# A change to a kernel

A Trainium2 kernel in Tile. Each change is traced through the code before it is run; then its result is given, and at the end why.

## The inputs

The reference program's inputs, by name, type and shape:

~~~text
x: float32 [4, 56, 56, 96]
L0_conv_norm_w: float32 [96]
L0_conv_norm_b: float32 [96]
L0_conv_in_w: float32 [384, 96]
L0_conv_out_w: float32 [96, 192]
L0_conv_ssm_dtw: float32 [4, 192, 12]
L0_conv_ssm_dtb: float32 [4, 192]
L0_conv_ssm_xw: float32 [4, 44, 192]
L0_conv_ssm_Alog: float32 [4, 192, 16]
L0_conv_ssm_D: float32 [4, 192]
L0_conv_dir_w: float32 [4]
L0_conv_norm2_w: float32 [96]
L0_conv_norm2_b: float32 [96]
L0_conv_ffn_w1: float32 [384, 96]
L0_conv_ffn_b1: float32 [384]
L0_conv_ffn_w2: float32 [96, 384]
L0_conv_ffn_b2: float32 [96]
L1_conv_dw_w: float32 [96, 1, 3, 3]
L1_conv_dw_b: float32 [96]
L1_conv_bn1_g: float32 [96]
L1_conv_bn1_b: float32 [96]
L1_conv_bn1_m: float32 [96]
L1_conv_bn1_v: float32 [96]
L1_conv_pw_w: float32 [96, 96]
L1_conv_pw_b: float32 [96]
L1_conv_bn2_g: float32 [96]
L1_conv_bn2_b: float32 [96]
L1_conv_bn2_m: float32 [96]
L1_conv_bn2_v: float32 [96]
L1_conv_ln_g: float32 [96]
L1_conv_ln_b: float32 [96]
L1_conv_in_proj_w: float32 [384, 96]
L1_conv_conv_w: float32 [192, 1, 3, 3]
L1_conv_conv_b: float32 [192]
L1_conv_x_proj_w: float32 [4, 38, 192]
L1_conv_dt_w: float32 [4, 192, 6]
L1_conv_dt_b: float32 [4, 192]
L1_conv_A_logs: float32 [768, 16]
L1_conv_Ds: float32 [768]
L1_conv_out_norm_g: float32 [192]
L1_conv_out_norm_b: float32 [192]
L1_conv_out_proj_w: float32 [96, 192]
L1_conv_fus_w: float32 [96, 192]
L1_conv_fus_b: float32 [96]
L1_conv_fus_ln_g: float32 [96]
L1_conv_fus_ln_b: float32 [96]
L2_attn_Wqkv: float32 [96, 288]
L2_attn_bqkv: float32 [288]
L2_attn_Wff: float32 [96, 96]
L2_attn_bff: float32 [96]
L2_ffn_W1: float32 [384, 96]
L2_ffn_b1: float32 [384]
L2_ffn_W2: float32 [96, 384]
L2_ffn_b2: float32 [96]
L3_attn_Wqkv: float32 [96, 288]
L3_attn_bqkv: float32 [288]
L3_attn_Wff: float32 [96, 96]
L3_attn_bff: float32 [96]
L3_ffn_W1: float32 [384, 96]
L3_ffn_b1: float32 [384]
L3_ffn_W2: float32 [96, 384]
L3_ffn_b2: float32 [96]
~~~

## The kernel

This version passes the check below. Parts that the changes do not touch are left out, as marked.

~~~python
from contextlib import ExitStack
from itertools import chain, cycle
import numpy as np
import concourse.bass as bass
import concourse.tile as tile
from concourse import mybir
from concourse._compat import with_exitstack
from concourse.masks import make_identity
F32 = mybir.dt.float32
F16 = mybir.dt.float16
BF16 = mybir.dt.bfloat16
F8 = mybir.dt.float8e5
AF = mybir.ActivationFunctionType
ALU = mybir.AluOpType
AX = mybir.AxisListType
NB = 4
HS = 56
L = HS * HS
C = 96
DI = 192
NS = 16
NE = 2
NG = 3
NQ = 4
NT = 112
CW = 448
CR = CW // HS
NCW = L // CW
CS = 448
TOKENS = slice(1, CS + 1)
NCS = L // CS
RANK = (12, 6)
NW, LATE_NW = 13, 20
NWIN = 3
OWN = (3, 4)
OWN_TAIL = (3,)
SPARE = (1.2, 3.0)
ACT_LIMIT, PE_LIMIT = 4.3, 6.0
SOFTPLUS = 2
BANKS, LATE_BANKS = 2, 4
DEPTH, LATE_DEPTH = 3, 6
ORDER = (((0, 0), (0, 1), (1, 0), (1, 1)), ((0, 1), (1, 0), (1, 1), (0, 0)))
WD = NE * 128 + NE * C + NE + NE * NQ * NG
class Cols:
    def __init__(self, rows):
        self.rows, self.parts, self.at, self.n = rows, [], {}, 0
    def add(self, name, a):
        a = np.asarray(a)
        a = a.reshape(a.shape[0], -1)
        if a.shape[0] < self.rows:
            a = np.concatenate([a, np.zeros((self.rows - a.shape[0], a.shape[1]), a.dtype)], 0)
        self.at[name] = (self.n, a.shape[1])
        self.parts.append(a)
        self.n += a.shape[1]
    def array(self):
        return np.ascontiguousarray(np.concatenate(self.parts, 1))
def _in_blocks(w):
    u, z = w[..., :DI], w[..., DI:]
    return np.concatenate([u[..., :128], z[..., :128], u[..., 128:], z[..., 128:]], -1)
def lay_out(i):
    i = {k: np.asarray(v) for k, v in i.items()}
    c96, c128, w96, w128, q96, q128 = Cols(C), Cols(128), Cols(C), Cols(128), Cols(C), Cols(128)
    p0, p1 = "L0_conv_", "L1_conv_"
    for n in ("norm_w", "norm_b", "norm2_w", "norm2_b", "ffn_b2"):
        c96.add("0" + n, i[p0 + n][:, None])
    for n in (
        "dw_b bn1_g bn1_b bn1_m bn1_v pw_b bn2_g bn2_b bn2_m bn2_v ln_g ln_b fus_b fus_ln_g fus_ln_b"
    ).split():
        c96.add("1" + n, i[p1 + n][:, None])
    c96.add("1dw_w", i[p1 + "dw_w"].reshape(C, 9))
    for l in "23":
        c96.add(l + "bq", i[f"L{l}_attn_bqkv"][:C, None])
# ... lines 73 to 75 left out
    scan = (
        (i[p0 + "ssm_xw"], i[p0 + "ssm_dtw"], i[p0 + "ssm_dtb"], i[p0 + "ssm_Alog"], i[p0 + "ssm_D"]),
        (
            i[p1 + "x_proj_w"],
            i[p1 + "dt_w"],
            i[p1 + "dt_b"],
            i[p1 + "A_logs"].reshape(4, DI, NS),
            i[p1 + "Ds"].reshape(4, DI),
        ),
    )
    wd = np.zeros((2, 4, 128, WD), np.float32)
    for l, (xw, dw, db, al, dd) in enumerate(scan):
        r = RANK[l]
        for k in range(4):
# ... lines 90 to 95 left out
            wt[32 : 32 + r] = dw[k].T
            bias = np.zeros((128, NE), np.float32)
            bias[:C] = db[k].reshape(NE, C).T
            a = al[k].reshape(NE, NG, 32, 4, NQ).transpose(3, 2, 0, 4, 1).reshape(128, -1)
            wd[l, k] = np.concatenate([m.reshape(128, -1), wt, bias, a], 1)
        c128.add(f"{l}D", dd.T.reshape(NE, C, 4).swapaxes(0, 1))
    c128.add("0dir", np.broadcast_to(i[p0 + "dir_w"], (128, 4)))
    c128.add("0b1", i[p0 + "ffn_b1"].reshape(3, 128).T)
    for n, v in (
        ("1conv_b", i[p1 + "conv_b"][:, None]),
        ("1conv_w", i[p1 + "conv_w"].reshape(DI, 9)),
        ("1g", i[p1 + "out_norm_g"][:, None]),
        ("1b", i[p1 + "out_norm_b"][:, None]),
    ):
        c128.add(n + "a", v[:128])
        c128.add(n + "b", v[128:])
    w96.add("0in", _in_blocks(i[p0 + "in_w"].T))
    w96.add("1in", _in_blocks(i[p1 + "in_proj_w"].T))
    w96.add("0w1", i[p0 + "ffn_w1"].T)
    w96.add("1pw", i[p1 + "pw_w"])
    f = i[p1 + "fus_w"].T
    w96.add("1fa", f[:C])
    w96.add("1fb", f[C:])
    w96.add("1out", i[p1 + "out_proj_w"])
    w = i[p0 + "out_w"].T
    w128.add("0outa", w[:128])
# ... lines 122 to 131 left out
    arrays.update({k: v.array() for k, v in cols.items()})
    return arrays, {k: v.at for k, v in cols.items()}
class Net:
    def __init__(self, ctx, tc, aps, at, out):
        self.tc, self.nc, self.aps, self.at, self.out = tc, tc.nc, aps, at, out
        pool = lambda name, **kw: ctx.enter_context(tc.tile_pool(name=name, **kw))
        self.const = pool("const", bufs=1)
        self.big = pool("big", bufs=1)
        self.psum = pool("psum", bufs=1, space=bass.MemoryType.PSUM)
        self.dram = pool("dram", bufs=1, space=bass.MemoryType.DRAM)
        self.nw, self.depth, self.banks, self.ring = NW, DEPTH, BANKS, None
# ... lines 143 to 146 left out
        self.held, self.lend, self.live, self.g = 0, 0, [], {}
        self.backlog, self.limit, self.paced = [0.0, 0.0], ACT_LIMIT, False
        self.U = [self.big.tile([C, L], F32, name=f"U{e}") for e in range(NE)]
        self.Y = [self.big.tile([C, L], F32, name=f"Y{e}") for e in range(NE)]
        self.wp = pool("work", bufs=2)
        self.scan_pool = ExitStack()
        self.sp = self.scan_pool.enter_context(tc.tile_pool(name="scan", bufs=2))
        self.pool = pool
        d = lambda name, *shape: [self.dram.tile(list(shape), F32, name=f"{name}{i}") for i in range(NB)]
        self.xd, self.xrd = d("x", C, L), d("xr", C, L)
        self.ud, self.zd, self.yd, self.md = d("u", DI, L), d("z", DI, L), d("y", DI, L), d("m", DI, L)
    def late(self):
        self.scan_pool.close()
        self.wp = self.pool("late", bufs=2)
        self.nw, self.depth, self.banks = LATE_NW, LATE_DEPTH, LATE_BANKS
        tags = (("ps", BANKS), ("da0", 1), ("da1", 1), ("da2", 1), ("pp", 1), ("b", 1), ("y", 1))
        self.ring = cycle([t for t in tags for _ in range(t[1])])
    def ps(self):
        tag, bufs = next(self.ring) if self.ring else ("ps", BANKS)
        return self.psum.tile([128, 512], F32, tag=tag, name=tag, bufs=bufs)
    def w(self, rows=128):
        return self.wp.tile([128, CW], F32, tag="w", name="w", bufs=self.nw)[:rows]
    def par(self, group, name):
        a, n = self.at[group][name]
        return self.tiles[group][:, a : a + n]
    def fold(self, name, w, g=None):
        nc = self.nc
        n = w.shape[1]
        o = self.const.tile([C, n], F32, name=name)
        if g is not None:
            nc.vector.tensor_scalar_mul(o, w, g)
            w = o
        ps = self.ps()
        nc.tensor.matmul(ps[:C, :n], self.avg96, w, start=True, stop=True)
        nc.vector.tensor_tensor(o, w, ps[:C, :n], ALU.subtract)
        return o
    def fold_bias(self, name, w, b, extra=None):
        nc = self.nc
        o = self.const.tile([128, 3], F32, name=name)
        ps = self.ps()
        for m in range(3):
            nc.tensor.matmul(ps[:, m : m + 1], w[:, 128 * m : 128 * m + 128], b, start=True, stop=True)
        if extra is None:
            nc.vector.tensor_copy(o, ps[:, :3])
        else:
            nc.vector.tensor_tensor(o, ps[:, :3], extra, ALU.add)
        return o
    def small(self, name, rows, cols, *terms):
        nc = self.nc
        o = self.const.tile([rows, cols], F32, name=name)
        ps = self.ps()
        for i, (a, b) in enumerate(terms):
            nc.tensor.matmul(ps[:rows, :cols], a, b, start=i == 0, stop=i == len(terms) - 1)
        nc.vector.tensor_copy(o, ps[:rows, :cols])
        return o
    def setup(self):
        nc, tc, const = self.nc, self.tc, self.const
        par = self.par
        self.tiles = {}
        for g in ("c96", "c128", "w128"):
            t = const.tile(list(self.aps[g].shape), F32, name=g)
            nc.scalar.dma_start(t, self.aps[g])
            self.tiles[g] = t
        self.qkv = const.tile([C + 1, 2, 3 * C], F32, name="qkv")
        for n in range(2):
            nc.scalar.dma_start(self.qkv[C : C + 1, n, :], self.aps["bqkv"][n : n + 1, :])
        self.ident = const.tile([128, 128], F32, name="ident")
        make_identity(nc, self.ident)
        self.four = const.tile([128, 32], F32, name="four")
        nc.vector.tensor_reduce(self.four, self.ident.rearrange("p (s d) -> p d s", s=4), AX.X, ALU.add)
        self.avg96 = const.tile([C, C], F32, name="avg96")
        nc.vector.memset(self.avg96, 1.0 / C)
        self.cen96 = const.tile([C, C], F32, name="cen96")
        nc.vector.tensor_tensor(self.cen96, self.ident[:C, :C], self.avg96, ALU.subtract)
        self.avg192 = const.tile([128, 1], F32, name="avg192")
        nc.vector.memset(self.avg192, 1.0 / DI)
        self.neg192 = const.tile([128, 128], F32, name="neg192")
        nc.vector.memset(self.neg192, -1.0 / DI)
        self.cen192 = const.tile([128, 128], F32, name="cen192")
        nc.vector.tensor_tensor(self.cen192, self.ident, self.neg192, ALU.add)
        self.power = const.tile([128, 4], F32, name="power")
        nc.vector.memset(self.power, -0.5)
        self.eps = {}
        for e in (1e-5, 1e-6):
            self.eps[e] = const.tile([128, 1], F32, name=f"eps{int(1e6 * e + 0.5)}")
            nc.vector.memset(self.eps[e], e)
        self.mask = const.tile([C, 6, 16], F32, name="mask")
# ... lines 234 to 242 left out
        w = const.tile([128, 4], F32, name="wts")
        m = const.tile([128, 1], F32, name="wmax")
# ... lines 245 to 251 left out
        self.cscale = const.tile([128, 4], F32, name="cscale")
# ... lines 253 to 255 left out
        for l in range(2):
            dv = par("c128", f"{l}D")[:C].rearrange("p (e k) -> p e k", e=NE)
            s = const.tile([C, NE], F32, name=f"dsum{l}")
            if l == 0:
                dw = const.tile([C, NE, 4], F32, name="dw")
# ... lines 261 to 263 left out
            g = const.tile([C, NE, C], F32, name=f"skip{l}")
# ... lines 265 to 268 left out
        for n, bias in (("bn1", "1dw_b"), ("bn2", "1pw_b")):
            s = const.tile([C, 1], F32, name=n + "s")
            t = const.tile([C, 1], F32, name=n + "t")
# ... lines 272 to 279 left out
        self.w1q = const.tile([C, 2, 3, 128], F8, name="w1q")
        self.w2q = const.tile([128, 2, 3, C], F8, name="w2q")
        self.b1q = const.tile([128, 2, 3], F32, name="b1q")
        self.b2q = const.tile([C, 2], F32, name="b2q")
        with tc.tile_pool(name="stage", bufs=1) as st:
            self.sel = const.tile([128, NQ, 128], BF16, name="sel")
            parts = st.tile([128, 128], F32, name="parts")
# ... lines 287 to 293 left out
            t = st.tile([C, 2, 3, 128], F32, name="q96")
            nc.scalar.dma_start(t.rearrange("p l m f -> p (l m f)"), self.aps["q96"])
            nc.vector.tensor_copy(self.w1q, t, saturate=False)
            t = st.tile([128, 2, 3, C], F32, name="q128")
            nc.scalar.dma_start(t.rearrange("p l m f -> p (l m f)"), self.aps["q128"])
            nc.vector.tensor_copy(self.w2q, t, saturate=False)
            for n, l in enumerate("23"):
                t = st.tile([128, 3], F8, name="b1s")
                nc.vector.tensor_copy(t, par("c128", l + "b1"), saturate=False)
                nc.vector.tensor_copy(self.b1q[:, n, :], t)
                t = st.tile([C, 1], F8, name="b2s")
                nc.vector.tensor_copy(t, par("c96", l + "b2"), saturate=False)
                nc.vector.tensor_copy(self.b2q[:, n : n + 1], t)
            t = st.tile(list(self.aps["w96"].shape), F32, name="w96")
# ... lines 308 to 320 left out
            self.wff = const.tile([C, 2, C], F32, name="wff")
            self.wqt = const.tile([C, 2, C], F32, name="wqt")
            for n, l in enumerate("23"):
                f = st.tile([C, 3 * C], F32, name="qkvf")
# ... lines 325 to 333 left out
            t = st.tile([C, C], F32, name="pws")
# ... lines 335 to 340 left out
            for n, s in (("a", slice(0, 128)), ("b", slice(128, DI))):
                rows = s.stop - s.start
                y = self.small("wy" + n, rows, C, (out[:, s], par("w96", "1fb")))
                for l, p in ((self.wyg, "1g"), (self.wyb, "1b")):
                    t = const.tile([rows, C], F32, name="w" + p + n)
                    nc.vector.tensor_scalar_mul(t, y, par("c128", p + n)[:rows])
                    l.append(t)
    def in_order(self, a, orient, lo, n):
        a = a.rearrange("p (h w) -> p w h" if orient else "p (h w) -> p h w", w=HS)
        return a[:, lo // HS : (lo + n) // HS, :]
    def pp(self):
        return self.psum.tile([128, 512], F32, tag="pp", name="pp", bufs=1)[:, :CS]
    def project_step(self, ch, e):
        if e == 0:
            ch.ps = self.pp()
        self.nc.tensor.matmul(
            ch.ps.rearrange("p (a b) -> p a b", b=HS), ch.par.wx[:, e],
            self.in_order(self.U[e], ch.orient, ch.c * CS, CS), start=e == 0, stop=e == NE - 1,
        )
    def parameters(self, ch):
        nc, sp = self.nc, self.sp
        if ch.step == 0:
            self.p = p = Step()
            wd = sp.tile([128, WD], F32, name="wd")
# ... lines 365 to 371 left out
            p.na = sp.tile([128, NE, NQ, NG], F32, name="na")
            p.carry = sp.tile([128, NE, NQ, NG], F32, name="carry")
        ch.par = self.p
    def inputs(self, ch):
        if ch.first:
            assert (ch.l, ch.i) in self.ready
            for n in range(NCS)[:: -1 if ch.rev else 1]:
                a = slice(n * CS, (n + 1) * CS)
                for e in range(NE):
                    self.nc.sync.dma_start(self.U[e][:, a], self.ud[ch.i][C * e : C * e + C, a])
    def rows(self, ch):
        nc, sp, p = self.nc, self.sp, ch.par
        if ch.step == 0:
            na = p.na.rearrange("p e q g -> p (e q g)")
            nc.scalar.activation(na, p.alog, AF.Exp)
            nc.scalar.mul(na, na, -1.0)
        ch.cf = sp.tile([128, CS], F32, name="cf")
        if ch.l == 0:
            nc.scalar.activation(ch.cf, ch.ps, AF.Copy, scale=self.cscale[:, ch.k : ch.k + 1])
        else:
            nc.scalar.copy(ch.cf, ch.ps)
    def step_sizes(self, ch):
        nc = self.nc
        ch.cd = self.dram.tile([2 * NS, CS], F32, tag="cd", name="cd", bufs=3)
        nc.sync.dma_start(ch.cd, ch.cf[: 2 * NS])
        ch.pd = [self.step_size(ch, 0, self.pp())]
    def step_size(self, ch, e, ps):
        rows = slice(32, 32 + RANK[ch.l])
        self.nc.tensor.matmul(ps[:C], ch.par.wt[rows, C * e : C * e + C], ch.cf[rows], start=True, stop=True)
        return ps[:C]
    def step_size_ahead(self, ch):
        if self.held < BANKS:
            ch.pd.append(self.step_size(ch, 1, self.ps()[:, :CS]))
    def softplus(self, ch):
        for e in range(NE):
            if e == len(ch.pd):
                ch.pd.append(self.step_size(ch, e, self.pp()))
            dt = self.sp.tile([C, CS], F32, name="dtc")
            self.nc.scalar.activation(dt, ch.pd[e], AF.Softplus, bias=ch.par.dtb[:, e : e + 1])
            ch.dtc.append(dt)
    def times_u(self, ch, e):
        du = self.sp.tile([C, CS], F32, name="duc")
        self.nc.gpsimd.tensor_tensor(
            du.rearrange("p (a b) -> p a b", b=HS),
            ch.dtc[e].rearrange("p (a b) -> p a b", b=HS),
            self.in_order(self.U[e], ch.orient, ch.c * CS, CS),
            ALU.mult,
        )
        ch.duc.append(du)
    def park(self, l, t):
        d = self.dram.tile([C, CS], F32, tag="dd", name="dd", bufs=8)
        self.nc.sync.dma_start(d, t)
        l.append(d)
    def spread(self, l, d, name):
        t = self.sp.tile([128, NG, CS], F32, name=name)
        for s in range(4):
            self.nc.sync.dma_start(t[32 * s : 32 * s + 32], d.rearrange("(g d) t -> d g t", d=32))
        l.append(t)
    def fetch(self, ch, q):
        t = self.sp.tile([128, 2, CS], F32, name="cb", bufs=6)
        rows = ch.cd.rearrange("(k n) t -> n k t", k=2)
        for s in range(4):
            self.nc.sync.dma_start(t[32 * s : 32 * s + 32], rows[q + 4 * s].partition_broadcast(32))
        ch.cb.append(t)
    def prepare(self, ch, follow, r):
        if r == 0:
            self.spread(ch.du, ch.dud[1], "du")
            self.spread(ch.dt, ch.dtd[1], "dt")
            self.fetch(ch, 3)
        if follow is None:
            return
        if r == 0:
            self.rows(follow)
        elif r == 1:
            self.step_sizes(follow)
            self.split(follow, 0)
        elif r == 2:
            self.softplus(follow)
            self.split(follow, 1)
        elif r == 3:
            self.times_u(follow, 0)
            for e in range(NE):
                self.park(follow.dtd, follow.dtc[e])
        elif r == 4:
            self.times_u(follow, 1)
            self.park(follow.dud, follow.duc[0])
            self.spread(follow.dt, follow.dtd[0], "dt")
        elif r == 5:
            self.park(follow.dud, follow.duc[1])
            self.spread(follow.du, follow.dud[0], "du")
        if r > 4:
            self.fetch(follow, r - 5)
    def prepare_ahead(self, far, r):
        if far is not None:
            if r == 2:
                self.parameters(far)
            elif r == 5:
                self.inputs(far)
            elif r > 5:
                self.project_step(far, r - 6)
    def spread_b(self, ch, q):
        ps = self.psum.tile([128, 512], F32, tag="b", name="b", bufs=1)[:, :CS]
        self.nc.tensor.matmul(ps, self.sel[:, q], self.upper(ch.cf), start=True, stop=True)
        return ps
    def upper(self, x):
        return x.bitcast(BF16).rearrange("p (t h) -> p t h", h=2)[:, :, 1]
    def split(self, ch, n):
        x = ch.cf[64 + 32 * n :]
        self.nc.gpsimd.tensor_tensor(x, x, self.upper(x), ALU.subtract)
    def scans(self):
        nc, sp = self.nc, self.sp
        chunks = []
        for l in range(2):
            for i in range(NB):
                for n, (orient, rev) in enumerate(ORDER[l]):
                    for step in range(NCS):
                        ch = Step()
                        ch.l, ch.i, ch.orient, ch.rev, ch.step = l, i, orient, rev, step
                        ch.k = 2 * orient + rev if l == 0 else orient + 2 * rev
                        ch.c = NCS - 1 - step if rev else step
                        ch.n, ch.first = n, n == 0 and step == 0
                        ch.skip = n == 0
                        ch.last = n == 3 and step == NCS - 1
                        for n_ in ("dt", "du", "cb", "dtc", "duc", "dtd", "dud"):
                            setattr(ch, n_, [])
                        chunks.append(ch)
        first, second = chunks[:2]
        self.held = 0
        self.parameters(first)
        self.inputs(first)
        self.project_step(first, 0)
        self.project_step(first, 1)
        for r in range(8):
            self.prepare(Step(), first, r) if r else self.rows(first)
        self.parameters(second)
        self.project_step(second, 0)
        self.project_step(second, 1)
        rounds = [(ch, e, q) for ch in chunks for e in range(NE) for q in range(NQ)]
        nexts = dict(zip(chunks, chunks[1:]))
        afters = dict(zip(chunks, chunks[2:]))
        da = [self.psum.tile([128, 512], F32, name=f"da{g}")[:, : CS + 2] for g in range(NG)]
        for t in da:
            nc.vector.memset(t, 0.0)
        def decay(n, g):
            ch, e, q = rounds[n]
            nc.scalar.activation(da[g][:, TOKENS], ch.dt[e][:, g], AF.Exp, scale=ch.par.na[:, e, q, g : g + 1])
        def begin(n):
            ch, e, q = rounds[n]
            b = self.spread_b(ch, q)
            v = sp.tile([128, NG, CS + 2], F32, name="v", bufs=3)
            ahead = NQ * e + q not in (OWN_TAIL if ch.l and ch.i else OWN)
            if ahead:
                nc.gpsimd.tensor_tensor(v[:, 2, TOKENS], ch.du[e][:, 2], ch.cb[q][:, 1], ALU.mult)
            if ch.step:
                at = CS + 1 if ch.rev else 0
                nc.scalar.copy(v[:, :, at : at + 1], ch.par.carry[:, e, q].unsqueeze(2))
            return b, v, ahead
        nxt = begin(0)
        for g in range(NG):
            decay(0, g)
        late = []
        for n, (ch, e, q) in enumerate(rounds):
            r = NQ * e + q
            c = 1 if ch.step else 0
            way = slice(CS + c, 0, -1) if ch.rev else slice(1 - c, CS + 1)
            end = 1 if ch.rev else CS
            b, v, ahead = nxt
            for g in range(2 if ahead else 3):
                nc.vector.tensor_tensor(v[:, g, TOKENS], ch.du[e][:, g], b, ALU.mult)
            more = n + 1 < len(rounds)
            if more:
                nxt = begin(n + 1)
            ended = None
            if len(late) == 2:
                ended = late.pop(0)
                self.add_up(*ended)
            self.prepare(ch, nexts.get(ch), r)
            self.half_round()
            self.spend((0.6, 0, 3.8, 0, 0, 0, 0, 0)[r], (0, 1.3, 0, 0, 0, 0, 1.3, 1.3)[r] + 1.3 * (r % NQ == 2))
            self.limit = ACT_LIMIT if r >= SOFTPLUS else 0.5 + 0.95 * 2 * (SOFTPLUS - r)
            yield "C", n, r
            self.prepare_ahead(afters.get(ch), r)
            for g in range(NG):
                if g == 2:
                    self.half_round()
                    if ended and ended[2] == NQ - 1:
                        self.spend(0.6, 0)
                        self.keep_sums(*ended[:3])
                    if r < SOFTPLUS:
                        self.limit -= 0.95
                    yield "F", n, r
                    if r == 1 and ch in nexts:
                        self.step_size_ahead(nexts[ch])
                nc.vector.tensor_tensor_scan(
                    v[:, g, way], da[g][:, way], v[:, g, way], 0.0, ALU.mult, ALU.add
                )
                if g == 2 and ch.step < NCS - 1:
                    nc.scalar.copy(ch.par.carry[:, e, q].unsqueeze(2), v[:, :, end : end + 1])
                if more:
                    decay(n + 1, g)
            hc = sp.tile([128, NG, CS], F32, name="hc")
            nc.gpsimd.tensor_tensor(hc, v[:, :, TOKENS], ch.cb[q][:, 0].unsqueeze(1).to_broadcast([128, NG, CS]), ALU.mult)
            late.append((ch, e, q, hc))
        for ended in late:
            self.add_up(*ended)
        self.keep_sums(ch, e, q)
        yield "C", len(rounds), 0
    def add_up(self, ch, e, q, hc):
        nc = self.nc
        if q == 0:
            self.y = self.psum.tile([128, 512], F32, tag="y", name="y", bufs=1)[:, :CS]
            o = self.y[:C].rearrange("p (a b) -> p a b", b=HS)
            a, w = (self.U[e], self.skip[ch.l][:, e]) if ch.skip else (self.Y[e], self.ident[:C, :C])
            nc.tensor.matmul(o, w, self.in_order(a, ch.orient, ch.c * CS, CS), start=True, stop=False)
        for n, g in enumerate((0, 1, 2, 2)):
            nc.tensor.matmul(
                self.y[32 * n : 32 * n + 32], self.four, hc[:, g], start=n == 3, stop=n == 3 or q == NQ - 1,
            )
    def keep_sums(self, ch, e, q):
        y = self.in_order(self.Y[e], ch.orient, ch.c * CS, CS)
        self.nc.scalar.copy(y, self.y[:C].rearrange("p (a b) -> p a b", b=HS))
        if ch.n < 3:
            return
        s = slice(ch.c * CS, (ch.c + 1) * CS) if ch.orient == 0 else slice(0, L)
        if ch.orient == 0 or ch.last:
            self.nc.sync.dma_start(self.yd[ch.i][C * e : C * e + C, s], self.Y[e][:, s])
        if e == NE - 1:
            self.kept = (ch.l, ch.i, ch.step + 1)
    def factor(self, *x):
        xc = self.ps()[:C, :CW]
        for n, t in enumerate(x):
            self.nc.tensor.matmul(xc, self.cen96, t, start=n == 0, stop=n == len(x) - 1)
        return xc
    def squares(self, xc):
        sq = self.w(xc.shape[0])
        self.nc.scalar.activation(sq, xc, AF.Square)
        return sq
    def spread_factor(self, eps, *terms):
        nc = self.nc
        ps = self.ps()
        blocks = [slice(q * NT, (q + 1) * NT) for q in range(4)]
        for q, b in enumerate(blocks):
            for n, (sq, avg) in enumerate(terms):
                nc.tensor.matmul(ps[:NT, q : q + 1], sq[:, b], avg, start=n == 0, stop=n == len(terms) - 1)
        yield "F0 a.3"
        rs = self.wp.tile([NT, 4], F32, name="rs", bufs=6)
        nc.scalar.activation(rs, ps[:NT, :4], AF.Identity, bias=self.eps[eps][:NT])
        nc.gpsimd.tensor_tensor(rs, rs, self.power[:NT], ALU.pow)
        yield "C1 p2.4"
        ps = self.ps()[:C, :CW]
        for q, b in enumerate(blocks):
            nc.tensor.matmul(
                ps[:, b], rs[:, q : q + 1].to_broadcast([NT, C]), self.ident[:NT, :NT], start=True, stop=True
            )
        return ps
    def normed(self, eps, x, held, out=None):
        xc = self.factor(x)
        yield "F0 a.5"
        sq = self.squares(xc)
        yield "C1 p1"
        f = yield from self.spread_factor(eps, (sq, self.avg96[:, :1]))
        yield f"C{held}"
        out = self.w(C) if out is None else out
        self.nc.vector.tensor_tensor(out, x, f, ALU.mult)
        return out
    def project(self, l, i, xr, s):
        nc = self.nc
        b = self.in_b[l]
        d = (self.ud, self.md)[l][i]
        yield "C2 p2.6"
        ps = []
        for m in (1, 2):
            ps.append(self.ps()[:, :CW])
            nc.tensor.matmul(ps[-1], self.in_w[l][:, 128 * m : 128 * m + 128], xr, start=True, stop=True)
        yield "C1 a3.8"
        t = [self.w(), self.w()]
        nc.scalar.activation(t[0], ps[0], AF.Silu, bias=b[:, 1:2])
        nc.scalar.activation(t[1][64:], ps[1][64:], AF.Silu, bias=b[64:, 2:3])
        yield "F1 a.6 p1.3"
        nc.scalar.activation(t[1][:64], ps[1][:64], AF.Identity, bias=b[:64, 2:3])
        p = self.ps()[:, :CW]
        nc.tensor.matmul(p, self.in_w[l][:, :128], xr, start=True, stop=True)
        yield "F0 a.6"
        nc.sync.dma_start(self.zd[i][:128, s], t[0])
        nc.sync.dma_start(self.zd[i][128:, s], t[1][64:])
        nc.sync.dma_start(d[128:, s], t[1][:64])
        t = self.w()
        nc.scalar.activation(t, p, AF.Identity, bias=b[:, 0:1])
        yield "C0"
        nc.sync.dma_start(d[:128, s], t)
    def get(self, d, rows, s):
        t = self.w(rows)
        self.nc.sync.dma_start(t, d[:, s])
        return t
    def diagonals(self, *weights):
        t = self.wp.tile([128, 9, 192], F32, name="dg", bufs=1)
        out, n = [], 0
        for w in weights:
            p = w.shape[0]
            d = t[:p, :, n : n + p]
            for tap in range(9):
                self.nc.gpsimd.tensor_scalar_mul(d[:, tap], self.ident[:p, :p], w[:, tap : tap + 1])
                yield "F0"
            out.append(d)
            n += p
        return out
    def conv(self, diag, win, lo, *parts):
        taps = [4, 0, 1, 2, 3, 5, 6, 7, 8]
        for n, tap in enumerate(taps):
            dy, dx = tap // 3 - 1, tap % 3 - 1
            x0, x1 = max(0, -dx), min(HS, HS - dx)
            for ps, r0, rows in parts:
# ... lines 684 to 688 left out
                )
            if n % 2 and n < 8:
                yield ("F1 p2.2", "C1 p2.2")[n // 2 % 2]
    def window(self, d, rows, c):
        lo, hi = max(0, CR * c - 1), min(HS, CR * c + CR + 1)
        t = self.wp.tile([128, CR + 2, HS], F32, name="win", bufs=NWIN)[:rows]
        self.nc.sync.dma_start(
            t[:, : hi - lo].rearrange("p a b -> p (a b)"), d[:, lo * HS : hi * HS]
        )
        return t, lo
    def overlap(self, part, n, depth=9, ready=lambda c: True):
        live, c = [], 0
        while live or c < n:
            if self.slot == "C" and c < n and len(self.live) < min(depth, self.depth) and ready(c):
                live.append([part(c), "C0", 0])
                self.live.append(live[-1])
                c += 1
            for g in list(live):
                place, *times = g[1].split()
                new = int(place[1:])
                times = {t[0]: float(t[1:]) for t in times}
                act, pe = times.get("a", 0.0), times.get("p", 0.0)
                fits = sum(h[2] for h in self.live) - g[2] + new <= self.banks - self.lend
                if place[0] == self.slot and fits and self.room(act, pe):
                    self.spend(act, pe)
                    g[1], g[2] = next(g[0], None), new
                    if g[1] is None:
                        live.remove(g)
                        self.live.remove(g)
            self.held = sum(h[2] for h in self.live)
            yield
    def spend(self, act, pe):
        self.backlog = [a + b for a, b in zip(self.backlog, (act, pe))]
    def half_round(self):
        self.backlog = [max(0.0, a - b) for a, b in zip(self.backlog, SPARE)]
    def room(self, act, pe):
        a, p = self.backlog
        return not self.paced or (act == 0 or a + act <= self.limit) and (pe == 0 or p + pe <= PE_LIMIT)
    def load(self, i):
        nc = self.nc
        def part(c):
# ... lines 730 to 735 left out
            for q in range(4):
                nc.tensor.transpose(ps[:, q * NT : (q + 1) * NT], t[:, q, :], self.ident[:NT, :NT])
            yield "F0 a.5"
            x = self.w(C)
            nc.scalar.copy(x, ps)
            yield "C1 p1.3"
            nc.sync.dma_start(self.xd[i][:, s], x)
            xr = yield from self.normed(1e-6, x, 0)
# ... lines 744 to 746 left out
    def middle(self, i):
# ... lines 748 to 750 left out
        def part(c):
            s = slice(c * CW, (c + 1) * CW)
            d, z = self.yd[i], self.zd[i]
            ya, yb, za, zb = self.get(d[:128], 128, s), self.get(d[128:], 64, s), self.get(z[:128], 128, s), self.get(z[128:], 64, s)
            x = self.get(self.xd[i], C, s)
            yield "C0"
            yield "C0"
# ... lines 758 to 760 left out
            ps = self.ps()[:C, :CW]
            nc.tensor.matmul(ps, par("w128", "0outa"), ya, start=True, stop=False)
            nc.tensor.matmul(ps, par("w128", "0outb")[:64], yb, start=False, stop=True)
            yield "C1 p1.3"
            nc.vector.tensor_tensor(x, x, ps, ALU.add)
            xr = yield from self.normed(1e-6, x, 1)
            g, ps = [], [self.ps()[:, :CW]]
            nc.tensor.matmul(ps[0], self.w1[:, :128], xr, start=True, stop=True)
            yield "C0 a3.2"
            g.append(self.w())
            nc.scalar.activation(g[0], ps[0], AF.Gelu, bias=self.b1[:, :1])
            yield "C2 p2.6"
            for m in (1, 2):
                ps.append(self.ps()[:, :CW])
                nc.tensor.matmul(ps[m], self.w1[:, m * 128 : (m + 1) * 128], xr, start=True, stop=True)
            yield "C0 a3.8"
            for m in (1, 2):
                g.append(self.w())
                nc.scalar.activation(g[m], ps[m], AF.Gelu, bias=self.b1[:, m : m + 1])
            yield "C1 p3.9"
            ps = self.ps()[:C, :CW]
            for m in range(3):
                nc.tensor.matmul(ps, w2[:, m, :], g[m], start=m == 0, stop=m == 2)
            yield "C1 p1.3"
            nc.vector.scalar_tensor_tensor(x, ps, par("c96", "0ffn_b2"), x, ALU.add, ALU.add)
            nc.sync.dma_start(self.xd[i][:, s], x)
# ... lines 787 to 792 left out
        def convolve(c):
# ... lines 794 to 799 left out
            yield from self.conv(dga, wa, lo, (ps, c * CR, CR))
            yield "C0 a3.2"
            t = self.w()
            nc.scalar.activation(t, ps, AF.Silu, bias=par("c128", "1conv_ba"))
            yield "C1 p2.2"
            ps = self.ps()
            o = [ps[64 * h : 64 * h + 64, : CW // 2] for h in range(2)]
            yield from self.conv(dgb, wb, lo, *[(o[h], c * CR + h * CR // 2, CR // 2) for h in range(2)])
            nc.sync.dma_start(self.ud[i][:128, s], t)
            yield "C0 a3.4"
            t = self.w(64)
            for h in range(2):
                nc.scalar.activation(
                    t[:, h * CW // 2 : (h + 1) * CW // 2], o[h], AF.Silu, bias=par("c128", "1conv_bb")[:64]
                )
            yield "C0"
# ... lines 816 to 818 left out
    def run(self, part):
        got = []
        def whole(_):
            yield "C1"
            got.append((yield from part))
        yield from self.overlap(whole, 1)
        return got[0]
    def fuse(self, i):
# ... lines 827 to 831 left out
        def part(c):
            s = slice(c * CW, (c + 1) * CW)
            d, z = self.yd[i], self.zd[i]
            za, zb = self.get(z[:128], 128, s), self.get(z[128:], 64, s)
            win, lo = self.window(self.xd[i], C, c)
            yield "C0"
            yield "C1 p2.2"
            ps = self.ps()[:C, :CW]
            yield from self.conv(dgx, win, lo, (ps, c * CR, CR))
            ya, yb = self.get(d[:128], 128, s), self.get(d[128:], 64, s)
            yield "F0 a.7"
            fo = self.w(C)
            nc.scalar.activation(fo, ps, AF.Relu, bias=self.bn1[1], scale=self.bn1[0])
            yield "C1 p3.9"
            ps = self.ps()[:C, :CW]
            nc.tensor.matmul(ps, self.wc, fo, start=True, stop=False)
            nc.tensor.matmul(ps, self.wyb[0], za, start=False, stop=False)
            nc.tensor.matmul(ps, self.wyb[1], zb, start=False, stop=True)
            yield "F0 a.6"
            nc.scalar.activation(fo, ps, AF.Identity, bias=self.bf)
            yield "C1 p2.6"
            pa = self.ps()[:, :CW]
            nc.tensor.matmul(pa, self.cen192, ya, start=True, stop=False)
            nc.tensor.matmul(pa, self.neg192[:64], yb, start=False, stop=True)
            yield "F1 a.5"
            sa = self.squares(pa)
            yield "C1 p2.6"
            nc.vector.tensor_tensor(za, za, pa, ALU.mult)
            pb = self.ps()[:64, :CW]
            nc.tensor.matmul(pb, self.neg192[:, :64], ya, start=True, stop=False)
            nc.tensor.matmul(pb, self.cen192[:64, :64], yb, start=False, stop=True)
            yield "F1 a.5"
            nc.scalar.activation(yb, pb, AF.Square)
            yield "C1 p1.5"
            nc.vector.tensor_tensor(zb, zb, pb, ALU.mult)
            f = yield from self.spread_factor(1e-5, (sa, self.avg192), (yb, self.avg192[:64]))
            yield "F0 a.5"
            rs = self.w(C)
            nc.scalar.copy(rs, f)
            yield "C1 p2.6"
            ps = self.ps()[:C, :CW]
            nc.tensor.matmul(ps, self.wyg[0], za, start=True, stop=False)
            nc.tensor.matmul(ps, self.wyg[1], zb, start=False, stop=True)
            yield "C1 p2.6"
            nc.vector.tensor_tensor(rs, rs, ps, ALU.mult)
            xc = self.factor(fo, rs)
            yield "F0 a1.1"
            sq = self.squares(xc)
            nc.scalar.activation(fo, xc, AF.Copy, scale=par("c96", "1fus_ln_g"))
            yield "C1 p1"
            f = yield from self.spread_factor(1e-5, (sq, self.avg96[:, :1]))
            yield "C1"
# ... lines 884 to 887 left out
            nc.gpsimd.tensor_tensor(x, fo, win[:, r : r + CR].rearrange("p a b -> p (a b)"), ALU.add)
            yield "F0 a.5"
            nc.scalar.activation(x, x, AF.Identity, bias=par("c96", "1fus_ln_b"))
            yield "C1 p1.3"
            nc.sync.dma_start(self.md[i][:C, s], x)
            yield from self.gram(0, i, c, x, s)
        yield from self.overlap(part, NCW, ready=lambda c: self.kept >= (1, i, c + 1))
    def attend(self, i):
        nc = self.nc
        par = self.par
        for n in range(2):
            wq, bq = yield from self.run(self.attention(n, self.g.pop(i)))
            def ffn(c):
                s = slice(c * CW, (c + 1) * CW)
                d = self.md[i][:C]
                x, xr = self.get(d, C, s), self.get(self.xrd[i], C, s)
                yield "C0"
                yield "C1 p1.3"
                ps = self.ps()[:C, :CW]
                nc.tensor.matmul(ps, wq, xr, start=True, stop=True)
                yield "C1 p1.3"
                nc.vector.scalar_tensor_tensor(x, ps, bq, x, ALU.add, ALU.add)
                xc = self.factor(x)
                yield "F0 a1.1"
                sq = self.squares(xc)
                xs = self.w(C)
                nc.scalar.copy(xs, xc)
                yield "C1 p1"
                f = yield from self.spread_factor(1e-5, (sq, self.avg96[:, :1]))
                yield "C1 p.6"
                xq = self.wp.tile([C, CW], F8, name="xq", bufs=self.depth)
                nc.vector.tensor_tensor(xq, xs, f, ALU.mult, saturate=False)
                h = self.wp.tile([128, 3, CW], F16, name="h", bufs=self.depth - 1)
                ps = self.ps()[:, :CW]
                nc.tensor.matmul(ps, self.w1q[:, n, 0, :], xq, start=True, stop=True)
                yield "F0 a1.1"
                nc.scalar.copy(h[:, 0], ps)
                nc.scalar.activation(h[:, 0], h[:, 0], AF.Relu, bias=self.b1q[:, n, :1])
                yield "C2 p1.2"
                ps = []
                for m in (1, 2):
                    ps.append(self.ps()[:, :CW])
                    nc.tensor.matmul(ps[-1], self.w1q[:, n, m, :], xq, start=True, stop=True)
                yield "F0 a2.2"
                for m in (1, 2):
                    nc.scalar.copy(h[:, m], ps[m - 1])
                    nc.scalar.activation(h[:, m], h[:, m], AF.Relu, bias=self.b1q[:, n, m : m + 1])
                yield "C1 p1.5"
                hq = self.wp.tile([128, 3, CW], F8, name="hq", bufs=self.depth - 1)
                nc.vector.tensor_copy(hq, h, saturate=False)
                ps = self.ps()[:C, :CW]
                for m in range(3):
                    nc.tensor.matmul(ps, self.w2q[:, n, m, :], hq[:, m], start=m == 0, stop=m == 2)
                yield "F0 a1.1"
                y = self.wp.tile([C, CW], F16, name="yq", bufs=self.depth - 1)
                nc.scalar.copy(y, ps)
                nc.scalar.activation(y, y, AF.Identity, bias=self.b2q[:, n : n + 1])
                yield "C0"
                nc.gpsimd.tensor_tensor(x, x, y, ALU.add)
                yield "C1 p1.3"
                if n == 0:
                    nc.sync.dma_start(d[:, s], x)
                    yield from self.gram(1, i, c, x, s)
                    return
                ps = self.ps()
                for q in range(4):
                    nc.tensor.transpose(ps[:NT, q * C : (q + 1) * C], x[:, q * NT : (q + 1) * NT], self.ident[:C, :C])
                yield "F0 a.5"
                o = self.w()
                nc.scalar.copy(o[:NT, : 4 * C], ps[:NT, : 4 * C])
                yield "C0"
                nc.sync.dma_start(
# ... lines 960 to 963 left out
    def gram(self, n, i, c, x, s):
        nc = self.nc
        xr = self.wp.tile([C + 1, CW], F32, name="xra", bufs=self.depth)
# ... lines 967 to 970 left out
        ps = self.ps()
        for q in range(4):
            nc.tensor.transpose(ps[:NT, q * m : (q + 1) * m], xr[:, q * NT : (q + 1) * NT], self.ident[:m, :m])
        yield "F0 a.5"
        t = self.w()
        nc.scalar.copy(t[:NT, : 4 * m], ps[:NT, : 4 * m])
        yield "C1 p2.4"
        ps = self.ps()[:m, :m]
# ... lines 979 to 982 left out
        if c == 0:
            self.g[i] = self.wp.tile([m, m], F32, name="gram", bufs=3)
            nc.vector.tensor_copy(self.g[i], ps)
        else:
            nc.vector.tensor_tensor(self.g[i], self.g[i], ps, ALU.add)
    def attention(self, n, g):
        nc = self.nc
        m = C + 1
        def step(rows, *terms):
            ps = self.ps()[:rows, :C]
            nc.tensor.matmul(ps, *terms, start=True, stop=True)
            o = self.wp.tile([m, C], F32, tag="at", name="at", bufs=2)[:rows]
            return ps, o
        ps, gv = step(m, g, self.qkv[:, n, 2 * C :])
        yield "C1"
        nc.vector.tensor_copy(gv, ps)
        ps, kv = step(C, gv, self.qkv[:, n, C : 2 * C])
        yield "C1"
        nc.vector.tensor_tensor(kv, ps, self.mask.rearrange("p a b -> p (a b)"), ALU.mult)
        ps, p = step(C, kv, self.wff[:, n])
# ... lines 1003 to 1005 left out
        ps = self.ps()[:C, :1]
        nc.tensor.matmul(ps, p, self.par("c96", l + "bq"), start=True, stop=True)
        yield "C1"
        bq = self.wp.tile([C, 1], F32, name="bq", bufs=2)
        nc.vector.tensor_tensor(bq, ps, self.par("c96", l + "bff"), ALU.add)
        ps, _ = step(C, self.wqt[:, n], p)
        yield "C0"
        wq = self.wp.tile([C, C], F32, name="wq", bufs=2)
# ... lines 1014 to 1018 left out
def tile_net(ctx: ExitStack, tc: tile.TileContext, aps, at, out):
    net = Net(ctx, tc, aps, at, out)
    def go_on(lanes):
        return [lane for lane in lanes if next(lane, lane) is not lane]
    def alone(lanes):
        net.slot, net.lend, net.paced = "C", 0, False
        while lanes:
            lanes = go_on(lanes)
            net.slot = "CF"[net.slot == "C"]
    alone([net.load(0)])
    beside = [
        [net.load(1), net.load(2), net.load(3)], [net.middle(0)], [net.middle(1)], [net.middle(2)], [net.middle(3)],
        [net.fuse(0), net.attend(0)], [net.fuse(1), net.attend(1)], [net.fuse(2), net.attend(2)],
    ]
    rounds = 4 * NCS * NE * NQ
    E = mybir.EngineType
    with tc.manual_schedule(engines={E.PE, E.Activation, E.DVE, E.Pool}):
        lanes = []
        for slot, n, r in net.scans():
            p, u = divmod(n, rounds)
            net.slot, net.lend, net.paced = slot, int(r == 1), True
            if slot == "C" and u == 2 and p < 8:
                assert p > 5 or not lanes
                lanes.append(chain(*beside[p]))
                if p == 7:
                    lanes.insert(0, chain(net.fuse(3), net.attend(3)))
            if n > 1 and p < 8:
                lanes = go_on(lanes)
    net.late()
    alone(lanes)
def kernel(**inputs):
    import concourse.bacc as _bacc
    from concourse.bass_utils import run_bass_kernel_spmd as _run
    shape, dtype = inputs["x"].shape, inputs["x"].dtype
    data, at = lay_out(inputs)
    nc = _bacc.Bacc("TRN2", target_bir_lowering=False, num_devices=1)
    arrays, aps = {}, {}
    for name, a in data.items():
        arrays[f"in_{name}_dram"] = a
        aps[name] = nc.dram_tensor(
            f"in_{name}_dram", a.shape, mybir.dt.from_np(a.dtype), kind="ExternalInput"
        ).ap()
    out = nc.dram_tensor("out_0_dram", (NB, L, C), mybir.dt.from_np(dtype), kind="ExternalOutput").ap()
    with tile.TileContext(nc) as tc:
        tile_net(tc, aps, at, out)
    r = _run(nc, [arrays], core_ids=[0])
    return r.results[0]["out_0_dram"].reshape(shape)
~~~

## The check

Each version is built for the chip and then run in the instruction-level simulator with its race detector on. The run must end, and the outputs must be finite and agree with the reference within bounds. A version can fail by a data race, a semaphore race, a deadlock, NaN or inf, wrong values, a read of memory that it has not written, or a refusal by the build. The simulator fills memory that was never written with NaN and refuses most reads of bytes that still belong to an earlier tile. Tile gives a tile its slot at its first write; tiles of one tag take their slots in the order in which the code first writes them, while other ready work may be reordered; a deadlock over slots is found when the kernel is built.

## Change 1, to the kernel above

~~~diff
--- before.py
+++ after.py
@@ -32,8 +32,8 @@
 RANK = (12, 6)
 NW, LATE_NW = 13, 20
 NWIN = 3
-OWN = (3, 4)
-OWN_TAIL = (3,)
+OWN = (3, 4, 6)
+OWN_TAIL = (3, 4)
 SPARE = (1.2, 3.0)
 ACT_LIMIT, PE_LIMIT = 4.3, 6.0
 SOFTPLUS = 2
@@ -522,10 +522,12 @@
             ahead = NQ * e + q not in (OWN_TAIL if ch.l and ch.i else OWN)
             if ahead:
                 nc.gpsimd.tensor_tensor(v[:, 2, TOKENS], ch.du[e][:, 2], ch.cb[q][:, 1], ALU.mult)
+            return b, v, ahead
+        def carried(n, v):
+            ch, e, q = rounds[n]
+            at = CS + 1 if ch.rev else 0
             if ch.step:
-                at = CS + 1 if ch.rev else 0
                 nc.scalar.copy(v[:, :, at : at + 1], ch.par.carry[:, e, q].unsqueeze(2))
-            return b, v, ahead
         nxt = begin(0)
         for g in range(NG):
             decay(0, g)
@@ -538,6 +540,11 @@
             b, v, ahead = nxt
             for g in range(2 if ahead else 3):
                 nc.vector.tensor_tensor(v[:, g, TOKENS], ch.du[e][:, g], b, ALU.mult)
+            self.prepare(ch, nexts.get(ch), r)
+            self.half_round()
+            self.spend((0.6, 0, 3.8, 0, 0, 0, 0, 0)[r], (0, 1.3, 0, 0, 0, 0, 1.3, 1.3)[r] + 1.3 * (r % NQ == 2))
+            self.limit = ACT_LIMIT if r >= SOFTPLUS else 0.5 + 0.95 * 2 * (SOFTPLUS - r)
+            yield "C", n, r
             more = n + 1 < len(rounds)
             if more:
                 nxt = begin(n + 1)
@@ -545,11 +552,6 @@
             if len(late) == 2:
                 ended = late.pop(0)
                 self.add_up(*ended)
-            self.prepare(ch, nexts.get(ch), r)
-            self.half_round()
-            self.spend((0.6, 0, 3.8, 0, 0, 0, 0, 0)[r], (0, 1.3, 0, 0, 0, 0, 1.3, 1.3)[r] + 1.3 * (r % NQ == 2))
-            self.limit = ACT_LIMIT if r >= SOFTPLUS else 0.5 + 0.95 * 2 * (SOFTPLUS - r)
-            yield "C", n, r
             self.prepare_ahead(afters.get(ch), r)
             for g in range(NG):
                 if g == 2:
@@ -569,6 +571,8 @@
                     nc.scalar.copy(ch.par.carry[:, e, q].unsqueeze(2), v[:, :, end : end + 1])
                 if more:
                     decay(n + 1, g)
+                    if g == 0:
+                        carried(n + 1, nxt[1])
             hc = sp.tile([128, NG, CS], F32, name="hc")
             nc.gpsimd.tensor_tensor(hc, v[:, :, TOKENS], ch.cb[q][:, 0].unsqueeze(1).to_broadcast([128, NG, CS]), ALU.mult)
             late.append((ch, e, q, hc))
@@ -647,8 +651,9 @@
         t = [self.w(), self.w()]
         nc.scalar.activation(t[0], ps[0], AF.Silu, bias=b[:, 1:2])
         nc.scalar.activation(t[1][64:], ps[1][64:], AF.Silu, bias=b[64:, 2:3])
-        yield "F1 a.6 p1.3"
+        yield "F0 a.6"
         nc.scalar.activation(t[1][:64], ps[1][:64], AF.Identity, bias=b[:64, 2:3])
+        yield "C1 p1.3"
         p = self.ps()[:, :CW]
         nc.tensor.matmul(p, self.in_w[l][:, :128], xr, start=True, stop=True)
         yield "F0 a.6"
@@ -708,7 +713,8 @@
                 new = int(place[1:])
                 times = {t[0]: float(t[1:]) for t in times}
                 act, pe = times.get("a", 0.0), times.get("p", 0.0)
-                fits = sum(h[2] for h in self.live) - g[2] + new <= self.banks - self.lend
+                held = sum(h[2] for h in self.live) - g[2] + new
+                fits = held <= self.banks - self.lend or new <= g[2] and held <= self.banks
                 if place[0] == self.slot and fits and self.room(act, pe):
                     self.spend(act, pe)
                     g[1], g[2] = next(g[0], None), new
@@ -920,21 +926,22 @@
                 h = self.wp.tile([128, 3, CW], F16, name="h", bufs=self.depth - 1)
                 ps = self.ps()[:, :CW]
                 nc.tensor.matmul(ps, self.w1q[:, n, 0, :], xq, start=True, stop=True)
-                yield "F0 a1.1"
+                hq = self.wp.tile([128, 3, CW], F8, name="hq", bufs=self.depth - 1)
+                yield "F0 a1.7"
                 nc.scalar.copy(h[:, 0], ps)
                 nc.scalar.activation(h[:, 0], h[:, 0], AF.Relu, bias=self.b1q[:, n, :1])
+                nc.scalar.activation(hq[:, 0], h[:, 0], AF.Copy, saturate=False)
                 yield "C2 p1.2"
                 ps = []
                 for m in (1, 2):
                     ps.append(self.ps()[:, :CW])
                     nc.tensor.matmul(ps[-1], self.w1q[:, n, m, :], xq, start=True, stop=True)
-                yield "F0 a2.2"
+                yield "F0 a3.3"
                 for m in (1, 2):
                     nc.scalar.copy(h[:, m], ps[m - 1])
                     nc.scalar.activation(h[:, m], h[:, m], AF.Relu, bias=self.b1q[:, n, m : m + 1])
+                    nc.scalar.activation(hq[:, m], h[:, m], AF.Copy, saturate=False)
                 yield "C1 p1.5"
-                hq = self.wp.tile([128, 3, CW], F8, name="hq", bufs=self.depth - 1)
-                nc.vector.tensor_copy(hq, h, saturate=False)
                 ps = self.ps()[:C, :CW]
                 for m in range(3):
                     nc.tensor.matmul(ps, self.w2q[:, n, m, :], hq[:, m], start=m == 0, stop=m == 2)
@@ -1036,7 +1043,7 @@
         lanes = []
         for slot, n, r in net.scans():
             p, u = divmod(n, rounds)
-            net.slot, net.lend, net.paced = slot, int(r == 1), True
+            net.slot, net.lend, net.paced = slot, int(r < 2), True
             if slot == "C" and u == 2 and p < 8:
                 assert p > 5 or not lanes
                 lanes.append(chain(*beside[p]))
~~~

### Trace

1. The hunks in order.
   - `OWN`, `OWN_TAIL`: more rounds leave `v[:, 2]` to DVE.
   - `begin`/`carried`: the Act copy of `carry` into `v` moves out of `begin`.
   - Round order: `prepare`, budget and `yield "C"` come before `begin(n + 1)` and `add_up`. This touches tags `b`, `y`, `pp`, `cf`, `cb`, `hc`.
   - After `decay(n + 1, 0)`, `carried(n + 1, nxt[1])` runs.
   - `project`: `F1 a.6 p1.3` splits into `F0 a.6` and `C1 p1.3`; tag `ps`.
   - `overlap`: a step that does not grow its share ignores `lend`.
   - `ffn`: `hq` is written by three Act copies instead of one DVE copy.
   - `lend` is 1 for r = 0 and 1, not only r = 1.

2. `OWN`. With r = 6 not ahead, the loop `range(2 if ahead else 3)` covers g = 0, 1, 2, so `v[:, 2, TOKENS]` is written by DVE. With l = 1, i > 0 the set is {3, 4}, and r = 6 stays with Pool. Each round writes each group exactly once.

3. Is the carry column written before the scan? At n = 0, `carried(1)` has step 0 and copies nothing. At n = 7, `carried(8)` reads `carry[:, 0, 0]`, which round 0 wrote at g = 2. The scan of round 8 comes later in the code, and Tile puts a wait on the column. Round 0 misses `carried`, but `ch.step` is 0 there and `way` is `slice(1, CS + 1)` or `slice(CS, 0, -1)`, so column 0 or CS + 1 is not read. At the last round `more` is false. The element of `carry` rewritten at g = 2 of round n belongs to round n, not n + 1.

4. Slots of `v`, three. For a round not ahead with step > 0, the first write is now the Act copy in round n at g = 0. It needs the slot of v(n-2), whose last reader is the Pool `hc` multiply issued at the end of round n-2. With step 0 and not ahead, the first write is DVE in round n+1, before `begin(n + 2)`. Tag order holds.

5. Tag `b`, one bank. `spread_b` for n+1 still follows the DVE multiplies that read b(n). For r = 7 it reads `follow.cf`, split at r = 1 and 2. `rows(follow)` at r = 0 needs the older of two `cf` slots; the previous chunk's last `spread_b` was issued during its r = 6. Nothing waits on a later instruction.

6. Tag `cb`, six slots. At r = 7 `follow` fetches its third and the seventh live tile takes the slot of `ch.cb[0]`, last read by the `hc` of r = 4. At r = 0 of the next chunk `cb[3]` takes `cb[1]`'s slot, read last at r = 5. `begin(n + 1)` at r = 7 uses `cb[0]`, fetched at r = 5, and at r = 6 uses `cb[3]`, fetched at r = 0.

7. `add_up` after the yield. `hc` has two slots; round n pops n-2 before it writes its own `hc`. `y` is copied by `keep_sums` at g = 2 of the round that popped q = 3, and the next q = 0 matmul is a round later. The matmul sequence into `y` is unchanged, so its has-written state is unchanged too.

8. `project`. After `C1 a3.8` only `ps[1]` is live. `F0 a.6` reads `ps[1][:64]` and releases it, so 0 is the true count; `C1 p1.3` then takes one bank and the last `F0` reads it. The DMAs of `t[0]` and `t[1]` still precede the rebinding of `t`.

9. The relaxed `fits` against two `ps` banks: `held <= self.banks` is still required. `step_size_ahead` takes a bank only when `self.held < BANKS`, and its tile is read by `softplus` in `prepare` at r = 2, which precedes the next `yield "C"`. No lane runs between them, and with held = 2 the `pp` path is used.

10. `hq` operands. `hq[:, 0]` is written on Act from SBUF F16 to SBUF F8, a place ScalarE may write. The value is the same F16 number, cast with the same `saturate=False`. All three thirds are written before the three `w2q` matmuls. Size and bufs are unchanged.

11. `hq` lifetime. It now runs from the first `F0 a1.7` to the matmuls of `C1 p1.5`, with depth - 1 = 2 slots for 3 parts. `h` had exactly this span (first Act write to the DVE copy in that same step) with the same 2 slots, so `hq` adds no constraint tighter than the old one on `h`. In the late phase, 5 slots for 6 parts follow the same pattern.

12. Can the third part reach its first `F0` while two wait at C2? C2 needs nobody else holding a bank. Let A and B wait with `hq` written and C lag. C drops to zero banks after `F0 a1.1` and after `F0 a.3`; at the next C slot A, being older, goes first. The old `lend` blocked C2 for one round, so it could cover one of these gaps. The new one covers r = 0 and 1, so both gaps could be covered: C takes `C1 p1` at r = 0, `C1 p2.4` at r = 1, `C1 p.6` at r = 2, then writes a third `hq`. Act would then wait on matmuls placed later in the manual order, a deadlock at build. It needs the gap to land exactly at r = 7 to 0, with A and B both waiting there. The Act limit at r = 1 (1.45 in slot F) and the 3.8 spent at r = 2 shift phases. The printed lines leave parts of `gram`, `attention` and `ffn` out, so the phase cannot be computed; this stays possible, not shown.

13. `w` tiles, NW = 13, depth 3. Peak sharing depends on the same phases; the extra project step can hold `t` one round longer if its bank is refused. A part of `middle` or `load` holds about three there, and the start of each part is unchanged. `assert p > 5 or not lanes`: 224 rounds per period against at most 21 parts of at most some two dozen C steps leaves room, even with C2 barred in two rounds of eight.

14. Weighing. The data path closes everywhere: the riskiest moved access, the carry column, is ordered by the later scan in code order and by `if ch.step`. The remaining risk is a slot deadlock from the wider `lend` acting on `h`/`hq`, which needs a particular alignment. The forecast is a pass, with deadlock as the main alternative.

Verdict before the run: it passes the check (chance of passing: 68 in 100).

### Result

The version deadlocked.

~~~text
DeadlockException: Deadlock detected!
Tile ps_42653 (needed by I-42654, InstMatmult from kernel.py::938) is waiting for a slot of tag 'ps' (without tag= or offset=, a tile's tag is its name) of pool 'psum' (bufs=2); all of that tag's slots are held by ps_42617, ps_42651.
Tile h_42616 (needed by I-42634, InstTensorCopy from kernel.py::931) is waiting for a slot of tag 'h' (without tag= or offset=, a tile's tag is its name) of pool 'work' (bufs=2); all of that tag's slots are held by h_42427, h_42466.
Tile dt_42679 (needed by I-42680, InstDMACopy from kernel.py::428) is waiting for a slot of tag 'dt' (without tag= or offset=, a tile's tag is its name) of pool 'scan' (bufs=2); all of that tag's slots are held by dt_42376, dt_42536.
Tile cb_42790 (needed by I-42791, InstDMACopy from kernel.py::434) is waiting for a slot of tag 'cb' (without tag= or offset=, a tile's tag is its name) of pool 'scan' (bufs=6); all of that tag's slots are held by cb_42420, cb_42459, cb_42498, cb_42541, cb_42717, cb_42750.
Tile wd_45995 (needed by I-45996, InstDMACopy from kernel.py::365) is waiting for a slot of tag 'wd' (without tag= or offset=, a tile's tag is its name) of pool 'scan' (bufs=2); all of that tag's slots are held by wd_41781, wd_43891.
Tile win_47585 (needed by I-47586, InstDMACopy from kernel.py::700) is waiting for a slot of tag 'win' (without tag= or offset=, a tile's tag is its name) of pool 'work' (bufs=3); all of that tag's slots are held by win_46623, win_46659, win_46864.
If the tiles on a line above must be live at the same time, raise bufs= for their tag or give some of them another tag.
  line 1069, in kernel: with tile.TileContext(nc) as tc:
~~~

## Why change 1 failed

Another version passed the same check. Against the failing version:

~~~diff
--- before.py
+++ after.py
@@ -428,7 +428,7 @@
             self.nc.sync.dma_start(t[32 * s : 32 * s + 32], d.rearrange("(g d) t -> d g t", d=32))
         l.append(t)
     def fetch(self, ch, q):
-        t = self.sp.tile([128, 2, CS], F32, name="cb", bufs=6)
+        t = self.sp.tile([128, 2, CS], F32, name="cb", bufs=5)
         rows = ch.cd.rearrange("(k n) t -> n k t", k=2)
         for s in range(4):
             self.nc.sync.dma_start(t[32 * s : 32 * s + 32], rows[q + 4 * s].partition_broadcast(32))
@@ -573,7 +573,7 @@
                     decay(n + 1, g)
                     if g == 0:
                         carried(n + 1, nxt[1])
-            hc = sp.tile([128, NG, CS], F32, name="hc")
+            hc = sp.tile([128, NG, CS], F32, name="hc", bufs=3)
             nc.gpsimd.tensor_tensor(hc, v[:, :, TOKENS], ch.cb[q][:, 0].unsqueeze(1).to_broadcast([128, NG, CS]), ALU.mult)
             late.append((ch, e, q, hc))
         for ended in late:
@@ -923,14 +923,16 @@
                 yield "C1 p.6"
                 xq = self.wp.tile([C, CW], F8, name="xq", bufs=self.depth)
                 nc.vector.tensor_tensor(xq, xs, f, ALU.mult, saturate=False)
-                h = self.wp.tile([128, 3, CW], F16, name="h", bufs=self.depth - 1)
+                hq = self.wp.tile([128, 3, CW], F8, name="hq", bufs=self.depth)
+                def relu(m, ps):
+                    h = self.wp.tile([128, CW], F16, name="h", bufs=2)
+                    nc.scalar.copy(h, ps)
+                    nc.scalar.activation(h, h, AF.Relu, bias=self.b1q[:, n, m : m + 1])
+                    nc.scalar.activation(hq[:, m], h, AF.Copy, saturate=False)
                 ps = self.ps()[:, :CW]
                 nc.tensor.matmul(ps, self.w1q[:, n, 0, :], xq, start=True, stop=True)
-                hq = self.wp.tile([128, 3, CW], F8, name="hq", bufs=self.depth - 1)
                 yield "F0 a1.7"
-                nc.scalar.copy(h[:, 0], ps)
-                nc.scalar.activation(h[:, 0], h[:, 0], AF.Relu, bias=self.b1q[:, n, :1])
-                nc.scalar.activation(hq[:, 0], h[:, 0], AF.Copy, saturate=False)
+                relu(0, ps)
                 yield "C2 p1.2"
                 ps = []
                 for m in (1, 2):
@@ -938,9 +940,7 @@
                     nc.tensor.matmul(ps[-1], self.w1q[:, n, m, :], xq, start=True, stop=True)
                 yield "F0 a3.3"
                 for m in (1, 2):
-                    nc.scalar.copy(h[:, m], ps[m - 1])
-                    nc.scalar.activation(h[:, m], h[:, m], AF.Relu, bias=self.b1q[:, n, m : m + 1])
-                    nc.scalar.activation(hq[:, m], h[:, m], AF.Copy, saturate=False)
+                    relu(m, ps[m - 1])
                 yield "C1 p1.5"
                 ps = self.ps()[:C, :CW]
                 for m in range(3):
~~~

The lines at fault are `h = self.wp.tile([128, 3, CW], F16, name="h", bufs=self.depth - 1)`, two slots for up to three live `ffn` parts, and the admission test `fits`, which counts `ps` banks and never `h` slots.

The message shows h_42427 and h_42466 holding both slots, each for an older part that still has thirds 1 and 2 to write. The third part's `nc.scalar.copy(h[:, 0], ps)`, I-42634, waits for a slot and so keeps ps_42617. An older part's C2 step then took ps_42651 and needs ps_42653. Its matmul waits for ps_42617, that bank waits for the copy, the copy waits for an older `h`, and that `h` waits for Act writes placed behind the copy. The cycle closes under `tc.manual_schedule`.

Likely trigger: `int(r < 2)` bars `C2` at r = 0 as well as r = 1, while one-bank steps still pass. The third part can thus overtake the waiting pair. The changed Act charges shift phases too.

In the repair, `relu` takes an `h` of one third and finishes with it inside one step, with no yield between. `hq`, which also had only `self.depth - 1` slots, stays live across the yields and now has `bufs=self.depth`, one per admissible part. The changed `bufs` of `cb` and `hc` play no part in this cycle. That removes the cycle whatever the phase.

On a chip. The build stops while the instructions are being ordered, so no program exists and nothing reaches a chip.

The trace in hindsight. Step 12 reached the mechanism for `hq`, a third part writing it ahead of two parts waiting at `C2 p1.2`, and said that it needs "the gap to land exactly at r = 7 to 0". It left this "possible, not shown" and still forecast a pass, which gave too little weight to an alignment that many parts and rounds can reach. The printed code already showed that nothing forbids it: `fits` counts only banks, depth is 3 and `h` has 2 slots. The widened `lend` also removed the r = 0 opening that let an older part go first. The ids support the picture: h_42427 and h_42466 follow cb_42420 and cb_42459, likely fetched at r = 5 and 6, and h_42616 comes after cb_42541, likely r = 0.

Step 11 closed on the old `h` having the same span with 2 slots. That compares lifetimes but not the admission order, which this change altered. It also watched `hq`, while the message names `h`, whose first Act write comes earlier in the step. The other suspicions were rightly closed.

To carry over. When a change alters which step of a manually ordered pipeline may go next, compare the slots of every tile held across a yield with the number of parts admitted. If there are fewer slots, find the rule that stops the extra part from overtaking the holders; the same tile lifetime in a passing version does not supply one.
